# A change to a kernel

A Trainium2 kernel in raw Bass. Each change is traced through the code before it is run; then its result is given, and at the end why.

## The inputs

The reference program's inputs, by name, type and shape:

~~~text
x: float32 [4, 512, 128]
ctx_1024: float32 [4, 32, 128]
mask_BxSxS2_bf1: bool [4, 512, 32]
mask_BxS2_bf1: bool [4, 32]
mask_BxS2_ff1: float32 [4, 32]
L0_xattn_qkv_w: float32 [384, 128]
L0_xattn_qkv_b: float32 [384]
L0_xattn_sa_out_w: float32 [128, 128]
L0_xattn_sa_out_b: float32 [128]
L0_xattn_in_proj_w: float32 [384, 128]
L0_xattn_in_proj_b: float32 [384]
L0_xattn_mha_out_w: float32 [128, 128]
L0_xattn_mha_out_b: float32 [128]
L0_xattn_lin1_w: float32 [512, 128]
L0_xattn_lin1_b: float32 [512]
L0_xattn_lin2_w: float32 [128, 512]
L0_xattn_lin2_b: float32 [128]
L0_xattn_ln1_g: float32 [128]
L0_xattn_ln1_b: float32 [128]
L0_xattn_ln2_g: float32 [128]
L0_xattn_ln2_b: float32 [128]
L0_xattn_ln3_g: float32 [128]
L0_xattn_ln3_b: float32 [128]
L0_ffn_w_switch: float32 [128, 8]
L0_ffn_b_switch: float32 [8]
L0_ffn_w1: float32 [8, 128, 512]
L0_ffn_b1: float32 [8, 512]
L0_ffn_w2: float32 [8, 512, 128]
L0_ffn_b2: float32 [8, 128]
L1_xattn_Wq: float32 [128, 128]
L1_xattn_Wkv: float32 [128, 256]
L1_xattn_Wo: float32 [128, 128]
L1_ffn_slot_query: float32 [1, 16, 128]
L1_ffn_d_Wq: float32 [128, 128]
L1_ffn_d_Wk: float32 [128, 128]
L1_ffn_d_Wv: float32 [128, 128]
L1_ffn_d_Wo: float32 [128, 128]
L1_ffn_d_bq: float32 [128]
L1_ffn_d_bk: float32 [128]
L1_ffn_d_bv: float32 [128]
L1_ffn_d_bo: float32 [128]
L1_ffn_c_Wq: float32 [128, 128]
L1_ffn_c_Wk: float32 [128, 128]
L1_ffn_c_Wv: float32 [128, 128]
L1_ffn_c_Wo: float32 [128, 128]
L1_ffn_c_bq: float32 [128]
L1_ffn_c_bk: float32 [128]
L1_ffn_c_bv: float32 [128]
L1_ffn_c_bo: float32 [128]
L1_ffn_e_ln_g: float32 [16, 128]
L1_ffn_e_ln_b: float32 [16, 128]
L1_ffn_e_W1: float32 [16, 128, 512]
L1_ffn_e_b1: float32 [16, 512]
L1_ffn_e_Wg: float32 [16, 128, 512]
L1_ffn_e_bg: float32 [16, 512]
L1_ffn_e_W2: float32 [16, 512, 128]
L1_ffn_e_b2: float32 [16, 128]
L2_xattn_Wq: float32 [64, 128]
L2_xattn_Wk: float32 [64, 128]
L2_xattn_Wv: float32 [64, 128]
L2_xattn_Wout: float32 [128, 64]
L2_ffn_w_g: float32 [128, 8]
L2_ffn_c_fc: float32 [8, 128, 512]
L2_ffn_c_proj: float32 [8, 512, 128]
L3_xattn_wq: float32 [128, 128]
L3_xattn_bq: float32 [128]
L3_xattn_wk: float32 [128, 128]
L3_xattn_bk: float32 [128]
L3_xattn_wv: float32 [128, 128]
L3_xattn_bv: float32 [128]
L3_xattn_wo: float32 [128, 128]
L3_xattn_bo: float32 [128]
L3_ffn_router_w: float32 [8, 128]
L3_ffn_w1: float32 [8, 128, 256]
L3_ffn_b1: float32 [8, 256]
L3_ffn_w2: float32 [8, 256, 128]
L3_ffn_b2: float32 [8, 128]
~~~

## The kernel

This version passes the check below. Parts that the changes do not touch are left out, as marked.

~~~python
from contextlib import ExitStack
import numpy as np
import concourse.bass as bass
from concourse import mybir
ALU = mybir.AluOpType
ACT = mybir.ActivationFunctionType
AX = mybir.AxisListType
F32 = mybir.dt.float32
BF16 = mybir.dt.bfloat16
F32R = mybir.dt.float32r
U8 = mybir.dt.uint8
U32 = mybir.dt.uint32
P = 128
B = 4
S = 512
D = 128
NK = 32
C = S // P
E = 8
SE = 16
SLOTS = 16
EPS = 1e-5
CAP0 = int(0.5 * B * S / E)
# ... lines 24 to 29 stand in the diff
    "L1": dict(H=2, nk=NK, dh=64, scale=64 ** -0.5),
    "CB": dict(H=16, nk=SLOTS, dh=8, scale=8 ** -0.5),
    "L2": dict(H=1, nk=NK, dh=64, scale=64 ** -0.5),
    "L3": dict(H=16, nk=NK, dh=8, scale=8 ** -0.5),
}
for _a in ATT.values():
    _a["PD"] = _a["H"] * _a["dh"]
    _a["R"] = _a["H"] * _a["nk"]
    _a["RB"] = min(P, _a["R"])
    _a["G"] = _a["R"] // _a["RB"]
    _a["hb"] = _a["RB"] // _a["nk"]
    _a["cpu"] = min(C, 512 // _a["R"])
    _a["nu"] = C // _a["cpu"]
    _a["at_once"] = 2
BY_DIM = ("L0", "CB", "L3")
def attention(n):
    a = ATT[n]
    return ([("score", n, u) for u in range(a["nu"])] + [("maxima", n)]
            + [("prob", n, g) for g in range(0, a["G"], a["at_once"])] + [("mix", n)])
def folded(n):
    return [("fscore", n), ("fsoft", n), ("turn", "soft", ATT[n]["H"], None, None), ("fout", n)]
def banks_used(q):
    return ATT[q[1]]["at_once"] if q[0] == "prob" else 1 if q[0] == "up" else 0
SEQ0 = [("stats", None, "x"), ("scale", "xn"), ("fuse",), ("turn", "xn", D, None, None), ("keys",), ("out", "L0so"),
        ("stats", "out", "r"), ("scale", "xn"), ("turn", "xn", D, "1", "mo"), ("heads",), ("project", "L0q"),
        *attention("L0"),
        ("out", "L0o"),
        ("stats", "out", "r"), ("scale", "xn"), ("turn", "xn", D, "2", "l2"), *[("up", f) for f in range(4)], ("down",),
        ("stats", "out", "r"), ("scale", "x3"), ("gain",), ("stats", "x3", "x"), ("scale", "xs"),
        ("turn", "xs", D, None, None), ("router", "wr0"),
        ("choose", "m0"), ("count", "m0"), ("place", "m0")]
SEQ1 = [("stats", "m0", "x"), ("scale", "xn"), ("turn", "xn", D, None, None), *folded("L1"),
        ("stats", "out2", "x"), ("scale", "xn"), ("turn", "xn", D, None, "CB"), ("project", "Dk"), ("values",),
        ("dscore", 0), ("dscore", 1), ("dturn", 0), ("dturn", 1), ("daverage",)]
SEQ2 = [("project", "CBq"), *attention("CB"), ("out", "CBo"),
        ("stats", "out", "x"), ("scale", "xn"), ("turn", "xn", D, None, None), *folded("L2"),
        ("stats", "out2", "x"), ("scale", "xs"), ("turn", "xs", D, None, None), ("router", "wr2"),
        ("choose", "m2"), ("count", "m2"), ("place", "m2")]
SEQ3 = [("stats", "m2", "x"), ("scale", "xn"), ("turn", "xn", D, None, "L3"), ("project", "L3q"), *attention("L3"),
        ("out", "L3o"), ("stats", "out", "x"), ("scale", "xn"), ("turn", "xn", D, None, None), ("router", "wr3")]
NORM_X3 = 4
ACT_SHARE = 2
BUSY = 14
LAST_TURN = sum(q[0] == "turn" for q in SEQ0 + SEQ1 + SEQ2 + SEQ3) - 1
TURNS_TO_SLOTS = sum(q[0] == "turn" for q in SEQ0 + SEQ1)
def wavefront(make, seq):
    stages = [make[name](*how) if name in make else None for name, *how in seq]
    for step in range(len(stages) + B - 1):
# ... lines 78 to 112 left out
    at, out = 0, {}
    for name, n in fields:
        out[name] = (at, at + n)
        at += n
    return out, at
SQ_AT, SQ_N = places(SQUARES)
COL_AT, COL_N = places(COLUMNS)
ROW_AT, ROW_N = places(ROWS)
CON_AT, CON_N = places(CONSTS)
NEG_AT, NEG_N = places(NEGS)
ROW_1 = ROW_AT["b1"][1]
def constants():
    out = np.zeros((P, CON_N), np.float32)
    p = np.arange(P)
    out[:, slice(*CON_AT["ident"])] = np.eye(P)
    out[:, slice(*CON_AT["tri"])] = p[:, None] <= p[None, :]
    out[:, slice(*CON_AT["ones"])] = 1.0
    out[:, slice(*CON_AT["first"])] = E - np.arange(E)
    out[:, slice(*CON_AT["base0"])] = CAP0 * np.arange(E) - 1 - SKIP
    out[:, slice(*CON_AT["base2"])] = CAP2 * np.arange(E) - 1 - SKIP
    out[:, slice(*CON_AT["tokid"])] = p[:, None] + P * np.arange(B * C)
    out[:, slice(*CON_AT["pos"])] = p[:, None] + P * np.arange(5)
    out[:, slice(*CON_AT["parity"])] = p[:, None] // NK % 2 == np.arange(2)
    out[:, slice(*CON_AT["chunk"])] = (p[:, None] // E) % C == np.arange(C)
    for n in BY_DIM:
        a = ATT[n]
        out[:, slice(*CON_AT[n + "_of"])] = p[:, None] // a["nk"] == np.arange(a["hb"] * a["dh"]) // a["dh"]
        sel = p[:, None] // a["nk"] == np.arange(a["hb"])
        out[:, slice(*CON_AT[n + "_sel"])] = np.where(sel, 1.0, 0.0)
    for n, a in ATT.items():
        out[:, slice(*CON_AT[n + "_dim"])] = (p[:, None] // a["dh"]) == np.arange(a["H"])
    return out
def head_signs():
    out = np.zeros((16, NEG_N), np.float32)
    for n in BY_DIM:
        a = ATT[n]
        of = np.arange(a["R"])[None, :] // a["nk"] == np.arange(a["H"])[:, None]
        out[:a["H"], slice(*NEG_AT[n])] = np.where(of, -1.0, 0.0)
    return out
def build(nc, ins, out):
    ctx = ExitStack()
    with ctx:
        def sb(name, shape, dt=F32):
            return ctx.enter_context(nc.sbuf_tensor(name, shape, dt))
        def under(name, shape):
            with nc.sbuf_tensor(name, shape, F32R) as t:
                return t
# ... lines 160 to 168 stand in the diff
        xT = sb("xT", [P, B, S])
        qTR = under("qTR", [P, B, S])
        qT = sb("qT", [P, B, S])
        bigR = under("bigR", [P, 4, B, S])
        big = sb("big", [P, 4, B, S])
        qR = bigR[:, 3, :, :]
        mT = bigR[0:16, 3, :, :]
        sq = sb("sq", [P, SQ_N])
        wout2 = sb("wout2", [64, D])
        col = sb("col", [P, COL_N])
        row = sb("row", [P, ROW_N])
        con = sb("con", [P, CON_N])
        mask_tok = sb("mask_tok", [P, B * C, NK], U8)
        mask2 = sb("mask2", [P, B, NK], U8)
        mask3 = sb("mask3", [P, B, NK])
        mask3c = sb("mask3c", [P, B])
        b2m0 = sb("b2m0", [E, D])
        b2m3 = sb("b2m3", [P, D])
        moe_r = under("moe_r", [P, E, 1024])
        moe_w = sb("moe_w", [P, E, 1024])
        RING = 5
        SLOT_BUFS = 10
        ring_r = under("ring_r", [P, RING, 3 * 512])
        ring = sb("ring", [P, RING, 3 * 512])
        sqrow = sb("sqrow", [P, D])
        lng = sb("lng", [P, D])
        lnb = sb("lnb", [P, D])
        KB, KR, VB = {}, {}, {}
        NL0, NL2 = B * ATT["L0"]["R"], B * NK
        kvR = under("kvR", [P, B, ATT["L3"]["R"]])
        kv = sb("kv", [P, NL0 + B * D])
        kr = sb("kr", [P, NL0], F32R)
        by_b = lambda ap: ap.rearrange("p (b r) -> p b r", b=B)
        for n in ("L0", "CB"):
            a = ATT[n]
            KB[n] = by_b(kv[:, 0:B * a["R"]])
            KR[n] = by_b(kr[:, 0:B * a["R"]])
            VB[n] = kv[:, NL0:NL0 + B * D].rearrange("p (b w) -> p b w", b=B)
        KR["L3"] = kvR
        KF = {n: sb("kf_" + n, [P, B, ATT[n]["R"]]) for n in ("L1", "L2")}
        VF = {"L1": sb("vf_L1", [P, B, D]), "L2": sb("vf_L2", [P, B, 2 * D])}
        rz = sb("rz", [P, S])
        ring_flat = ring[:, :, :].rearrange("p a b -> p (a b)")
        w3 = moe_w[:, 0:E // 2, :].rearrange("p a (c n) -> p (a c) n", c=2)
        w1_high = {"m2": ring_r[:, :, :].rearrange("p a b -> p (a b)")[:, 0:E * 512].rearrange("p (e n) -> p e n", e=E),
                   "m3": moe_r[:, E // 2:E // 2 + E // 4, :].rearrange("p a (c n) -> p (a c) n", c=4)}
        w1_low = {"m2": moe_r[:, :, 0:512],
# ... lines 216 to 230 left out
        madd2 = sb("madd2", [P, B, NK])
        m3c = sb("m3c", [P, B])
        m3r = sb("m3r", [P, B, NK], F32R)
        row0_r = sb("row0_r", [P, 1], F32R)
        neg = sb("neg", [P, NEG_N], F32R)
        lg = sb("lg", [P, B * C, E])
        lg2 = sb("lg2", [P, B * C, E])
        ga = sb("ga", [P, B * C, E])
        gb = sb("gb", [P, 2 * B * C, E])
        gt = sb("gt", [P, B * C, E])
        oh = sb("oh", [P, 2 * B * C, E], BF16)
        tri = sb("tri", [P, P], BF16)
        ones = sb("ones", [P, P], BF16)
        negmean = sb("negmean", [P, B * C])
        gm = sb("gm", [P, B * C])
        gs = sb("gs", [P, B * C])
        gate = sb("gate", [P, B * C, E])
        slot = sb("slot", [P, 2 * B * C])
        have = sb("have", [P, 2 * B * C])
        wgt = sb("wgt", [P, 2 * B * C])
        to_slot = sb("to_slot", [P, 2 * B * C], U32)
        first_n = sb("first_n", [P, E])
        dest_f = sb("dest_f", [P, 2, 5])
        dest = sb("dest", [P, 2 * E * 5], U32)
        zero = sb("zero", [P, D + 1])
        drop = sb("drop", [P, B * C])
        gateT = r_[:, 0:P]
        b2_blocks = rep[:, :, :]
        qblk = sb("qblk", [P, SE, SLOTS])
        dqT = sb("dqT", [P, SLOTS])
        dm = sb("dm", [P, B, 2])
        dsum = sb("dsum", [P, B, 2])
        drs = sb("drs", [P, B, 2])
        pair = rep[:, 0:2, :].rearrange("p a (h s) -> p (a h) s", s=SLOTS)
        attT = sb("attT", [P, P])
        orow = vr[:, 1, :]
        hrow = vr[:, 0, :]
        eb2 = sb("eb2", [P, D])
        oT = sb("oT", [P, B, SLOTS])
        flat = big[:, :, :, :].rearrange("p a b n -> p (a b n)")
        neg_in = flat[0:16, 0:NEG_N]
        hTm = xn[:, 0:8, :].rearrange("p a b -> p (a b)")[:, 0:QK * QT]
        uTm = flat[:, 0:4 * QK * QT].rearrange("p (f n) -> p f n", f=4)
        uu, gg, eu, eg, eb1, ebg = (flat[:, 4096 + 512 * j:4608 + 512 * j] for j in range(6))
        xg = flat[:, 0:1290].rearrange("p (g n) -> p g n", g=2)
        xgT = flat[:, 1290:2570].rearrange("p (g n) -> p g n", g=2)
        xg_high = bigR[:, :, :, :].rearrange("p a b n -> p (a b n)")[:, 1290:2570].rearrange("p (g n) -> p g n", g=2)
        xg_low = xTR[:, :, :].rearrange("p a b -> p (a b)")[:, 0:1280].rearrange("p (g n) -> p g n", g=2)
# ... lines 279 to 286 stand in the diff
        ld_vo = sem("ld_vo")
        ld_w = sem("ld_w")
        ld_w2 = sem("ld_w2")
        ld_c = sem("ld_c")
        ld_r0, ld_r = sem("ld_r0"), sem("ld_r")
        fuse_mm, fused = sem("fuse_mm"), sem("fused")
        ld_s = sem("ld_s")
        ld_m0 = sem("ld_m0")
        ld_m2 = sem("ld_m2")
        ld_m3 = sem("ld_m3")
        ld_e = [sem(f"ld_e{i}") for i in range(SLOT_BUFS)]
        zeroed, cleared = sem("zeroed"), sem("cleared")
        idx_ready, sent = sem("idx_ready"), sem("sent")
        g_ld = [sem("g_ld0"), sem("g_ld1")]
        gT_m, gT_s = sem("gT_m"), sem("gT_s")
        gy_mm, gy_sb = sem("gy_mm"), sem("gy_sb")
        gy_st = [sem("gy_st0"), sem("gy_st1")]
        def tile_sems(name):
            return [sem(f"{name}{t}") for t in range(B)]
        ld_x = tile_sems("ld_x")
        back = tile_sems("back")
        stored = sem("stored")
        dve_chain, pool_chain = sem("dve_chain"), sem("pool_chain")
        negs, masks, minus_half, res_ready = sem("negs"), sem("masks"), sem("minus_half"), sem("res_ready")
        var_ready, rstd_ready = tile_sems("var_ready"), tile_sems("rstd_ready")
        tok_ready, turned, xT_ready = sem("tok_ready"), sem("turned"), sem("xT_ready")
        qR_ready = sem("qR_ready")
        proj_mm, proj_ready = sem("proj_mm"), sem("proj_ready")
        out_mm = sem("out_mm")
        kv_rep, k_mm, k_sb, v_mm, v_sb, kv_ready = (sem(n) for n in ("kv_rep", "k_mm", "k_sb", "v_mm", "v_sb", "kv_ready"))
        s_mm, s_max = tile_sems("s_mm"), tile_sems("s_max")
        m_turned, mT_ready = sem("m_turned"), sem("mT_ready")
        blk_mm, blk_sb = tile_sems("blk_mm"), tile_sems("blk_sb")
        av_mm = sem("av_mm")
        f_mm, f_sb, f_exp = sem("f_mm"), sem("f_sb"), sem("f_exp")
        z_mm, mixed = sem("z_mm"), sem("mixed")
        h_mm, h_act, y_mm, y_used = sem("h_mm"), sem("h_act"), sem("y_mm"), sem("y_used")
        lg_mm, oh_ready, cum_mm = sem("lg_mm"), sem("oh_ready"), sem("cum_mm")
        gate_e, gate_ep, gate_ready, gT_mm, gT_sb, gb_mm = (sem(n) for n in ("gate_e", "gate_ep", "gate_ready", "gT_mm", "gT_sb", "gb_mm"))
        dq_mm, qblk_ready, dv_mm, dv_sb, da_mm, att_ready = (
            sem(n) for n in ("dq_mm", "qblk_ready", "dv_mm", "dv_sb", "da_mm", "att_ready"))
        dmax, dnorm, dp_mm, dp_sb = (tile_sems(n) for n in ("dmax", "dnorm", "dp_mm", "dp_sb"))
        nm_ready, tok_act = sem("nm_ready"), sem("tok_act")
        kb_ready, kr_ready, b3_in, split = sem("kb_ready"), sem("kr_ready"), sem("b3_in"), sem("split")
        x_high, x_low = sem("x_high"), sem("x_low")
        x3_dve, x3_gain = sem("x3_dve"), sem("x3_gain")
        o_var, o_rstd = sem("o_var"), sem("o_rstd")
        slot_mm, slot_rows, slot_zero, e_h, e_silu, ey_use, ld_eb = (
# ... lines 335 to 345 left out
        def bc(ap, shape, axes):
            for i in axes:
                ap = ap.unsqueeze(i)
            return ap.to_broadcast(shape)
        units0 = {"m0": 0, "m2": 4 * E}
        done0 = {"m0": 0, "m2": E}
        cols = lambda c: slice(P * c, P * c + P)
        KV = {"L0": 0, "CB": 1, "L3": 2}
        vf_t = {"L1": rep[:, :, :].rearrange("p b (c h k) -> p b c h k", c=2, h=2),
                "L2": vr[0:64, :, :].rearrange("p b (c k) -> p b c k", c=C)}
        keys_in = V("ctxT", 0, B * NK)
        block = ctx.enter_context(nc.Block())
        def by_expert(ap):
            return ap.rearrange("p (k m) -> p k m", m=QT)[:, :, 0:P].rearrange("p k (j c) -> p k j c", c=32)[:, :, :, 0:B]
        def slot_cols(ap, order):
            return ap.rearrange(f"p (j k b) -> p {order}", j=4, b=B)
        def slot_w(q):
            i = q % SLOT_BUFS
            return ring[:, i, :] if i < RING else moe_w[:, :, :].rearrange("p a b -> p (a b)")[:, 1536 * (i - RING):1536 * (i - RING + 1)]
        EY_ALL = 2 * SE // 3 + QK
        PLACED = {"m0": dict(cap=CAP0, eg=4, ranks=1), "m2": dict(cap=CAP2, eg=1, ranks=2)}
        for a in PLACED.values():
            a["nb"] = a["cap"] // P
            a["n"] = E
            a["steps"] = a["cap"] // P
            a["groups"] = a["n"] // a["eg"]
            a["gb"] = a["nb"] * a["eg"]
            a["pieces"] = 1 if a["cap"] <= 512 else 2
            a["N"] = a["cap"] // a["pieces"]
        def soft(name, t):
            return big[:, 0, t, 0:C * ATT[name]["R"]].rearrange("p (c h k) -> p c h k", c=C, h=ATT[name]["H"])
        def probs_T(t, c):
            return big[:, 2:4, t, :].rearrange("p g (c n) -> p g c n", c=C)[:, :, c, :]
        def moe_load(sp, name, w, F, done):
            for e in range(E):
                sp.dma_start(w[:, e, 0:F], ins[name + "w1"][e]).then_inc(done, 16)
                sp.dma_start(w[:, e, F:2 * F].rearrange("p (c n) -> p c n", n=D),
                             ins[name + "w2"][e].rearrange("(c p) n -> p c n", p=P)).then_inc(done, 16)
        def stores(name, experts):
            before = 0 if name == "m0" else 16 * PLACED["m0"]["nb"] * E // 2
            return before + 16 * PLACED[name]["nb"] * experts
        @block.sync
        def _(sp):
            for t in range(B):
                sp.dma_start(x[:, C * t:C * t + C, :], ins["x"][t].rearrange("(c p) d -> p c d", p=P)).then_inc(ld_x[t], 16)
            sp.dma_start(row[:, 0:ROW_1], ins["row"][:, 0:ROW_1].to_broadcast([P, ROW_1])).then_inc(ld_r0, 16)
            sp.dma_start(sq[:, SQ_AT["L0q"][0]:SQ_AT["L0o"][1]], ins["sq"][:, SQ_AT["L0q"][0]:SQ_AT["L0o"][1]]).then_inc(ld_w, 16)
            sp.dma_start(row[:, ROW_1:], ins["row"][:, ROW_1:].to_broadcast([P, ROW_N - ROW_1])).then_inc(ld_r, 16)
            sp.dma_start(neg_in, ins["neg"]).then_inc(ld_r, 16)
            sp.dma_start(sq[:, SQ_AT["L0o"][1]:], ins["sq"][:, SQ_AT["L0o"][1]:]).then_inc(ld_w2, 16)
            sp.dma_start(wout2[:, :], ins["wout2"]).then_inc(ld_w2, 16)
            moe_load(sp, "m0", moe_w, 512, ld_m0)
# ... lines 398 to 404 stand in the diff
            sp.dma_start(mask2[:, :, :], ins["mask2"].to_broadcast([P, B * NK]).rearrange("p (b k) -> p b k", b=B)).then_inc(ld_s, 16)
            sp.dma_start(mask3[:, :, :], ins["mask3"].to_broadcast([P, B * NK]).rearrange("p (b k) -> p b k", b=B)).then_inc(ld_s, 16)
            sp.dma_start(mask3c[:, :], ins["mask3c"]).then_inc(ld_s, 16)
            sp.dma_start(b2m0[:, :], ins["m0b2"]).then_inc(ld_s, 16)
            sp.dma_start(b2m3[:, :], ins["m3b2"]).then_inc(ld_s, 16)
            sp.dma_start(sqrow[:, :], ins["sqrow"]).then_inc(ld_s, 16)
            sp.dma_start(lng[:, :], ins["lng"]).then_inc(ld_s, 16)
            sp.dma_start(lnb[:, :], ins["lnb"]).then_inc(ld_s, 16)
            sp.dma_start(eb2[:, :], ins["eb2"]).then_inc(ld_s, 16)
            def slot_load(q):
                for j in range(3 * q, 3 * q + 3):
                    w = slot_w(q)[:, 512 * (j % 3):512 * (j % 3) + 512]
                    if j < 2 * SE:
                        sp.dma_start(w, ins[("ew1", "ewg")[j // 4 % 2]][4 * (j // 8) + j % 4]).then_inc(ld_e[q % SLOT_BUFS], 16)
                    else:
                        sp.dma_start(w.rearrange("p (c n) -> p c n", c=4),
                                     ins["ew2"][j - 2 * SE].rearrange("(c p) n -> p c n", p=P)).then_inc(ld_e[q % SLOT_BUFS], 16)
            def placed_traffic(name, k):
                a = PLACED[name]
                g0 = 0 if name == "m0" else PLACED["m0"]["groups"]
                sp.wait_ge(sent, 16 * B * C * (1 if name == "m0" else 3))
                for g in range(a["groups"]):
                    if g >= 2:
# ... lines 428 to 434 stand in the diff
                    for q in range(a["ranks"]):
                        rows = slice(q * B * S + t * S, q * B * S + (t + 1) * S)
                        sp.dma_start(yg[:, q, C * t:C * t + C, :], res_d[name][rows, :].rearrange("(c p) d -> p c d", p=P)).then_inc(back[t], 16)
            for q in range(RING):
                slot_load(q)
            placed_traffic("m0", 0)
            for q in range(RING, SLOT_BUFS):
                slot_load(q)
            sp.wait_ge(att_ready, B)
            sp.dma_start(eb1, ins["eb1"]).then_inc(ld_eb, 16)
            sp.dma_start(ebg, ins["ebg"]).then_inc(ld_eb, 16)
            for q in range(SLOT_BUFS, SE):
                sp.wait_ge(ey_use, q - SLOT_BUFS + 1)
                slot_load(q)
            sp.wait_ge(ey_use, EY_ALL)
            moe_load(sp, "m2", moe_w, 512, ld_m2)
            placed_traffic("m2", 1)
            moe_load(sp, "m3", w3, 256, ld_m3)
            for t in range(B):
                sp.wait_ge(y_used, E * B + t + 1)
                sp.dma_start(out[t].rearrange("(c p) d -> p c d", p=P), x[:, C * t:C * t + C, :]).then_inc(stored, 16)
            sp.wait_ge(stored, 16 * B)
        @block.tensor
        def _(pe):
            mm = nc.tensor.matmul
            n = dict(turn=0, proj=0, smax=0, att=0, blk=0, g=0, h=0, normed=0, after_average=0, mix=0)
            source = {"xn": xn, "xs": xs}
            wq = {"L0q": W("L0q"), "Dk": W("Dk"), "CBq": W("CBq"), "L3q": W("L3q")}
            wout = {"L0so": W("L0v"), "L0o": W("L0o"), "CBo": W("CBo"), "L3o": W("L3o")}
            wr = {k: W(k) for k in ("wr0", "wr2", "wr3")}
            def turn(src, width, affine, fold):
                k = n["turn"]
                n["turn"] += 1
                normed = None if n["after_average"] else n["normed"] - 1
                n["after_average"] = 0
                def stage(t):
                    pe.wait_ge(tok_ready, 4 * k + t + 1)
                    if normed is not None:
                        pe.wait_ge(tok_act, 4 * normed + t + 1)
                    if k == 0 and t == 0:
                        pe.wait_ge(ld_c, 16)
                    if k == 0 and t == B - 1:
                        pe.wait_ge(k_sb, 1)
                        pe.wait_ge(v_sb, 1)
                    for c in range(width if src == "soft" else C):
                        from_ = big[:, 0, t, cols(c)] if src == "soft" else source[src][:, C * t + c, 0:width]
                        last = nc.tensor.transpose(ps[2 * t][:, cols(c)], from_, ident)
# ... lines 482 to 528 left out
            def score(name, u):
# ... lines 530 to 533 left out
                def stage(t):
# ... lines 535 to 542 left out
                    for i in range(cpu):
                        o = ps[2 * t + u % 2][:, i * R:(i + 1) * R]
                        if name == "L3":
                            mm(o, row0_r[:, :].to_broadcast([P, P]), bc(m3r[:, t, :], [P, H, NK], [1]), start=True, stop=False)
# ... lines 547 to 558 left out
            def prob(name, g0):
# ... lines 560 to 563 left out
                rows = PD // a["G"]
                def stage(t):
# ... lines 566 to 571 left out
                    for g in range(g0, g0 + m):
                        mine = slice(rows * g, rows * (g + 1))
# ... lines 574 to 666 left out
            def count(name):
                k = 0 if name == "m0" else 1
                def stage(t):
# ... lines 670 to 672 left out
                    for c in range(C * t + C - 1):
                        later = min(C, C * t + C - 1 - c)
                        last = mm(o[:, (C - later) * E:], ones[:, :], bc(oh[:, c, :], [P, later, E], [1]),
# ... lines 676 to 725 left out
            def count_second():
                nb = B * C
                for c in range(nb):
                    mm(ps[2][:, 0:(nb + 1) * E], ones[:, :], bc(oh[:, c, :], [P, nb + 1, E], [1]), start=c == 0, stop=False)
# ... lines 730 to 732 left out
                for c in range(nb - 1):
                    last = mm(o[:, (c + 1) * E:], ones[:, :], bc(oh[:, nb + c, :], [P, nb - 1 - c, E], [1]),
                              start=False, stop=c == nb - 2)
                last.then_inc(cum_mm, 1)
            def keep_busy(bank, times):
                for _ in range(times):
                    mm(bank[:, :], ones[:, :], bc(tri[:, :], [P, C, P], [1]), start=True, stop=True)
# ... lines 740 to 743 left out
            def placed(name, k, loaded, bias, prepares):
                a = PLACED[name]
                nb, gb, eg, N = a["nb"], a["gb"], a["eg"], a["N"]
                if name == "m2":
                    pe.wait_ge(idx_ready, 2 * B)
                    count_second()
                pe.wait_ge(idx_ready, B if name == "m0" else 2 * B + 1)
                if name == "m0":
# ... lines 752 to 756 left out
                pe.wait_ge(sent, 16 * (B * C if name == "m0" else 3 * B * C))
# ... lines 758 to 760 left out
                if name == "m2":
                    pe.wait_ge(split, 8)
                def turn_group(g):
                    done = sum(1 for q in range(g + 1) if q % 2 == g % 2) + sum(1 for q in range(g0) if q % 2 == g % 2)
                    pe.wait_ge(g_ld[g % 2], 16 * done)
# ... lines 766 to 771 left out
                def hidden(i):
                    g, e = i // eg, i
                    pe.wait_ge(gT_s, g0 + g + 1)
                    at = (i % eg) * a["cap"]
                    for f in range(4):
                        for j in range(a["pieces"]):
# ... lines 778 to 781 left out
                            if name == "m2":
# ... lines 783 to 791 left out
                def results(i, units):
                    e = i
                    pe.wait_ge(h_act, units)
                    for b in range(nb):
                        q = i * nb + b
                        if q >= 2 or name == "m2":
# ... lines 798 to 888 left out
            placed("m0", 0, ld_m0, b2m0, [])
# ... lines 890 to 894 left out
            placed("m2", 1, ld_m2, None, ["L3"])
# ... lines 896 to 900 left out
        def _(act):
# ... lines 902 to 973 left out
            def scale(where):
# ... lines 975 to 977 left out
                dst = {"xn": xn, "xs": xs, "x3": xn}[where]
# ... lines 979 to 1001 left out
            def placed(name, k, fn, bias):
                a = PLACED[name]
                for i in range(a["n"]):
                    e = i
                    if i >= 2 or name == "m2":
                        act.wait_ge(gy_mm, done0[name] + (a["steps"] * (i - 1) if i else -1))
                    if name == "m2" and i == 1:
# ... lines 1009 to 1037 left out
            placed("m0", 0, ACT.Relu, "m0b1")
# ... lines 1039 to 1046 left out
            placed("m2", 1, ACT.Gelu, None)
# ... lines 1048 to 1051 left out
        def _(dve):
# ... lines 1053 to 1061 left out
            def stats(added, dst):
# ... lines 1063 to 1067 left out
                def stage(t):
# ... lines 1069 to 1071 left out
                    if added == "out":
# ... lines 1073 to 1076 left out
                        before = d[:, tt, :] if out_k else bc(ROW("so_b"), [P, C, D], [1])
# ... lines 1078 to 1099 left out
            def scale(where):
                k = n["norm"]
                src = r if (where == "xn" and k in (2, 3)) or where == "x3" else x
                dst = {"xn": xn, "xs": xs, "x3": xn}[where]
                def stage(t):
# ... lines 1105 to 1111 left out
                    if where == "xs":
                        i = v.tensor_copy(xs[:, chunks(t), D], K("tokid")[:, chunks(t)])
# ... lines 1114 to 1137 left out
            def fscore(name):
                n["smax"] += 1
                smax, H = n["smax"], ATT[name]["H"]
                def stage(t):
                    dve.wait_ge(s_mm[t], smax)
                    s_ = ps[2 * t + 1][:, 0:C * ATT[name]["R"]].rearrange("p (c h k) -> p c h k", c=C, h=H)
                    mask = bc(madd_t[:, t, :, :], [P, C, H, NK], [2]) if name == "L1" else bc(madd2[:, t, :], [P, C, H, NK], [1, 1])
# ... lines 1145 to 1147 left out
                    v.tensor_tensor(soft(name, t), soft(name, t), bc(top, [P, C, H, NK], [3]), ALU.subtract).then_inc(s_max[t], 1)
                return stage
            def fsoft(name):
                f, H = n["soft"], ATT[name]["H"]
                n["soft"] += 1
                def stage(t):
# ... lines 1154 to 1157 left out
                    v.tensor_tensor(soft(name, t), soft(name, t), bc(total, [P, C, H, NK], [3]), ALU.mult).then_inc(tok_ready, 1)
# ... lines 1159 to 1170 left out
            def router(name):
                k = n["lg"]
                n["lg"] += 1
                def stage(t):
                    dve.wait_ge(lg_mm, 4 * k + t + 1)
                    s_ = ps[2 * t + 1][:, 0:C * E].rearrange("p (c e) -> p c e", e=E)
                    if name == "wr0":
                        link(v.tensor_tensor(lg[:, chunks(t), :], s_, bc(ROW("sw_b"), [P, C, E], [1]), ALU.add))
# ... lines 1179 to 1200 left out
            def daverage():
                def stage(t):
# ... lines 1203 to 1205 left out
                    link(v.tensor_tensor(pair[:, :, :], ps[2 * t][:, 0:2 * P].rearrange("p (h s) -> p h s", h=SE),
                                         bc(K("CB_dim"), [P, SE, SLOTS], [2]), ALU.mult))
# ... lines 1208 to 1211 left out
            def first_largest(src, dst, kk):
                m = kk.stop - kk.start
                link(v.tensor_reduce(gm[:, kk], src, AX.X, ALU.max))
                link(v.tensor_tensor(gt[:, kk, :], src, bc(gm[:, kk], [P, m, E], [2]), ALU.is_equal))
                link(v.tensor_tensor(gt[:, kk, :], gt[:, kk, :], bc(K("first"), [P, m, E], [1]), ALU.mult))
                link(v.tensor_reduce(gs[:, kk], gt[:, kk, :], AX.X, ALU.max))
                v.tensor_tensor(dst, gt[:, kk, :], bc(gs[:, kk], [P, m, E], [2]), ALU.is_equal).then_inc(oh_ready, 1)
            def places(counted, kk, capacity, base):
# ... lines 1220 to 1223 left out
                link(v.tensor_tensor(g, counted, bc(K(base), [P, m, E], [1]), ALU.add))
# ... lines 1225 to 1231 left out
            def place(name):
                k = 0 if name == "m0" else 1
                def stage(t):
                    dve.wait_ge(cum_mm, 4 * k + t + 1)
                    places(ps[2 * t][:, 0:C * E].rearrange("p (c e) -> p c e", e=E), chunks(t), PLACED[name]["cap"],
                           "base0" if name == "m0" else "base2")
                return stage
            def prepared(name):
# ... lines 1240 to 1252 left out
                RB, PD = a["RB"], a["PD"]
# ... lines 1254 to 1256 left out
                if b:
                    v.tensor_tensor(o, i_, bc(ROW(b)[0:RB, :], [RB, B, PD], [1]), ALU.add).then_inc(v_sb, 1)
# ... lines 1259 to 1285 left out
            def fold_weights():
# ... lines 1287 to 1291 left out
                for c in range(2):
                    v.tensor_tensor(vf_t["L1"][:, :, c, :, :], bc(part(1, P), [P, B, 2, NK], [2]),
                                    bc(K("L1_dim"), [P, B, 2, NK], [1, 3]), ALU.mult)
                v.tensor_copy(vf_t["L2"], bc(part(3, 64), [64, B, C, NK], [2])).then_inc(f_sb, 1)
# ... lines 1296 to 1304 left out
            def second_largest():
                v.scalar_tensor_tensor(out=lg2[:, :, :], in0=oh[:, 0:nb, :], scalar=-BIG, in1=lg[:, :, :],
                                       op0=ALU.mult, op1=ALU.add)
                v.tensor_tensor(ga[:, :, :], lg[:, :, :], bc(gm[:, :], [P, nb, E], [2]), ALU.subtract).then_inc(gate_e, 1)
                n["two"] += 1
            def evacuate(name, k):
                a = PLACED[name]
                nb_, gb_, eg = a["nb"], a["gb"], a["eg"]
                g0 = 0 if name == "m0" else PLACED["m0"]["groups"]
                def group(g):
# ... lines 1315 to 1317 left out
                    for j in range(0, gb_, 4):
                        m = min(4, gb_ - j)
                        piece = slice(j * P, (j + m) * P)
                        if name == "m2":
# ... lines 1322 to 1346 left out
            def fetched(name, t):
                ranks = PLACED[name]["ranks"]
                dve.wait_ge(back[t], 16 * (1 if name == "m0" else 3))
# ... lines 1350 to 1373 left out
            for c in range(nb):
                i = v.scalar_tensor_tensor(out=x[:, c, :], in0=xs[:, c, 0:D], scalar=drop[:, c:c + 1], in1=x[:, c, :],
# ... lines 1376 to 1379 left out
            v.tensor_tensor(qblk[:, :, :], bc(dqT[:, :], [P, SE, SLOTS], [1]), bc(K("CB_dim"), [P, SE, SLOTS], [2]),
# ... lines 1381 to 1390 left out
            evacuate("m0", 0)
# ... lines 1392 to 1432 left out
            places(ps[2][:, E:(nb + 1) * E].rearrange("p (c e) -> p c e", e=E), slice(nb, 2 * nb), CAP2, "base2")
# ... lines 1434 to 1436 left out
            link(v.tensor_tensor(lg2[:, :, :], lg2[:, :, :], bc(gs[:, :], [P, nb, E], [2]), ALU.mult))
# ... lines 1438 to 1442 left out
            evacuate("m2", 1)
            v.tensor_tensor(b2_blocks, bc(b2m3[:, :], [P, C, D], [1]), bc(K("chunk"), [P, C, D], [2]), ALU.mult)
# ... lines 1445 to 1455 left out
            link(v.tensor_tensor(ga[:, :, :], ga[:, :, :], bc(gs[:, :], [P, nb, E], [2]), ALU.mult))
# ... lines 1457 to 1460 left out
            v.tensor_tensor(gate[:, :, :], lg2[:, :, :], bc(gs[:, :], [P, nb, E], [2]), ALU.mult).then_inc(gate_ready, 1)
# ... lines 1462 to 1465 left out
        def _(pool):
            g_ = nc.gpsimd
# ... lines 1468 to 1474 left out
            def rstd_of(rows, t, width, done):
                tt = slice(C * t, C * t + width)
                link(g_.tensor_scalar(rstd[0:rows, tt], mv[0:rows, tt, 1], EPS, None, ALU.add))
                g_.tensor_tensor(rstd[0:rows, tt], rstd[0:rows, tt], half[0:rows, 0:width], ALU.pow).then_inc(done, 1)
            def stats(added, dst):
                n["norm"] += 1
                k = n["norm"]
                def stage(t):
# ... lines 1483 to 1485 left out
                    g_.tensor_scalar(rstd[:, tt], mv[:, tt, 1], EPS, None, ALU.add).then_inc(pool_chain, 1)
                    g_.tensor_scalar(negmean[:, tt], mv[:, tt, 0], -1.0, None, ALU.mult)
                    pool.wait_ge(pool_chain, n["chain"])
                    g_.tensor_tensor(rstd[:, tt], rstd[:, tt], half[:, :], ALU.pow).then_inc(rstd_ready[t], 1)
                    pool.wait_ge(rstd_ready[t], k)
                    g_.tensor_tensor(negmean[:, tt], negmean[:, tt], rstd[:, tt], ALU.mult).then_inc(nm_ready, 1)
                return stage
            def turn(src, width, affine, fold):
# ... lines 1494 to 1498 left out
                def stage(t):
# ... lines 1500 to 1502 left out
                    over = lambda ap: bc(ap, [P, C, D], [1])
                    if fold in ("mo", "l2"):
                        if t == 0:
                            pool.wait_ge(ld_r, 32)
                            link(g_.tensor_tensor(ROW("b" + affine), ROW("b" + affine), ROW(fold + "_b"), ALU.add))
                        link(g_.tensor_tensor(r[:, tt, :], xn[:, tt, :], over(ROW("g" + affine)), ALU.mult))
                        i = g_.tensor_tensor(r[:, tt, :], r[:, tt, :], over(ROW("b" + affine)), ALU.add)
                    else:
                        i = g_.tensor_tensor(x[:, tt, :], x[:, tt, :], over(ROW(fold + "ob")), ALU.add)
                    i.then_inc(res_ready, 1)
                residual.append(stage)
                return None
            def scale(where):
                n["scale"] += 1
            def gain():
                k = n["scale"] - 1
                def stage(t):
                    pool.wait_ge(x3_dve, t + 1)
                    pool.wait_ge(tok_act, 4 * k + t + 1)
                    tt = slice(C * t, C * t + C)
                    g_.tensor_tensor(xn[:, tt, :], xn[:, tt, :], bc(ROW("g3"), [P, C, D], [1]), ALU.mult).then_inc(x3_gain, 1)
                return stage
            def up(f):
                if f == 0:
                    return residual.pop()
                if f != 1:
                    return None
                def stage(t):
                    tt = slice(C * t, C * t + C)
                    g_.tensor_tensor(x[:, tt, :], x[:, tt, :], bc(ROW("b3"), [P, C, D], [1]), ALU.add).then_inc(b3_in, 1)
                return stage
            def maxima(name):
                if name not in ("CB", "L3"):
                    return None
                mix, w, width, loaded = ("m2", moe_w, 512, ld_m2) if name == "CB" else ("m3", w3, 256, ld_m3)
                def stage(t):
                    if t == 0:
                        pool.wait_ge(loaded, 32 * E)
                    for e in (2 * t, 2 * t + 1):
                        link(g_.tensor_copy(w1_high[mix][:, e, :], w[:, e, 0:width]))
                        g_.tensor_tensor(w1_low[mix][:, e, :], w[:, e, 0:width], w1_high[mix][:, e, :].bitcast(F32),
                                         ALU.subtract).then_inc(split, 1)
                return stage
            def router(name):
                if name != "wr3":
                    return None
                def stage(t):
                    pool.wait_ge(x_high, t + 1)
                    g_.tensor_tensor(xnR[:, t, :], xT[:, t, :], qTR[:, t, :].bitcast(F32), ALU.subtract).then_inc(x_low, 1)
# ... lines 1552 to 1558 stand in the diff
                def stage(t):
                    if t == 0:
                        pool.wait_ge(cleared, 64)
                    pool.wait_ge(idx_ready, 4 * k + t + 1)
                    for c in range(C * t, C * t + C):
                        send(name, c)
                return stage
            def repeat(name, keys):
                a = ATT[name]
                k = KV[name]
                if k >= 1:
                    pool.wait_ge(v_mm, k)
                g_.tensor_copy(rep[:, :, 0:a["RB"]].rearrange("p b (h k) -> p b h k", h=a["hb"]),
                               bc(keys, [P, B, a["hb"], a["nk"]], [2])).then_inc(kv_rep, 1)
            def keys_by_heads(name):
                a = ATT[name]
                k = KV[name]
                PD, H, nk = (a[i] for i in ("PD", "H", "nk"))
                pool.wait_ge(k_sb, k + 1)
                for b in range(B):
                    i = g_.tensor_tensor(KB[name][0:PD, b, :].rearrange("p (h k) -> p h k", h=H),
                                     bc(kts[0:PD, b * nk:(b + 1) * nk], [PD, H, nk], [1]),
                                     bc(K(name + "_dim")[0:PD, :], [PD, H, nk], [2]), ALU.mult)
                i.then_inc(kb_ready, 1)
            def values_by_heads(name):
                a = ATT[name]
                k = KV[name]
                PD, H, RB, G, dh = (a[i] for i in ("PD", "H", "RB", "G", "dh"))
                pool.wait_ge(v_sb, k + 1)
                sel = K(name + "_sel")[0:RB, :]
                over = lambda ap: ap.rearrange("p b (g h d) -> p (b g) h d", h=a["hb"], d=dh)
                i = g_.tensor_tensor(over(VB[name]), over(vr[:, :, :]), bc(sel, [P, B * G, a["hb"], dh], [1, 3]), ALU.mult)
                i.then_inc(kv_ready, 1)
            def by_heads(name):
                keys_by_heads(name)
                values_by_heads(name)
            def heads():
                return residual.pop()
            def project(name):
                return residual.pop() if name in ("Dk", "L3q") else None
            def keys():
                def stage(t):
                    if t == 0:
                        by_heads("L0")
                return stage
            make = dict(keys=keys, heads=heads, project=project, gain=gain, place=place, stats=stats, scale=scale, turn=turn, up=up, maxima=maxima, router=router)
            def deliver(name, seen):
                a = PLACED[name]
                for i in range(a["n"]):
                    for b in range(a["nb"]):
                        pool.wait_ge(gy_sb, done0[name] + i * a["nb"] + b + 1)
                        at = (40 if seen else 0) + i * a["nb"] + b
                        g_.indirect_dma_start(out=res_d[name], out_offset=bass.IndirectOffsetOnAxis(ap=dest[:, at:at + 1], axis=0),
                                              in_=ysb[:, i % 2, cols(b)], in_offset=None, bounds_check=a["ranks"] * B * S - 1,
                                              oob_is_err=False).then_inc(gy_st[i % 2], 16)
            g_.memset(zero[:, 0:D], 0.0)
            g_.memset(zero[:, D:D + 1], SKIP).then_inc(zeroed, 1)
            g_.memset(attT[:, :], 0.0).then_inc(zeroed, 1)
            g_.memset(half[:, :], -0.5).then_inc(minus_half, 1)
            pool.wait_ge(minus_half, 1)
            pool.wait_ge(ld_c, 32)
            repeat("L0", heads_in)
            wavefront(make, SEQ0)
            deliver("m0", 0)
            wavefront(make, SEQ1)
            pool.wait_ge(turned, 4 * TURNS_TO_SLOTS)
            g_.memset(hTm[:, :], 0.0).then_inc(slot_zero, 1)
            pool.wait_ge(o_var, 1)
            rstd_of(P, 0, 1, o_rstd)
            pool.wait_ge(slot_rows, 1)
            g_.memset(uTm[:, :, :], 0.0).then_inc(slot_zero, 1)
            pool.wait_ge(slot_rows, 6)
            repeat("CB", oT[:, :, :])
            by_heads("CB")
            repeat("L3", heads_in)
            wavefront(make, SEQ2)
            pool.wait_ge(idx_ready, 2 * B + 1)
            for j in range(B * C, 2 * B * C):
                send("m2", j)
            pool.wait_ge(sent, 16 * 3 * B * C)
            by_heads("L3")
            deliver("m2", 1)
            wavefront(make, SEQ3)
def kernel(**inputs):
    import concourse.bacc as _bacc
    from concourse.bass_utils import run_bass_kernel_spmd as _run
    i = {k: np.asarray(v) for k, v in inputs.items()}
    T = lambda a: a.T
    rows_of = lambda a: np.concatenate([a[j * P:(j + 1) * P] for j in range(a.shape[0] // P)], axis=1)
    qkv, inp = i["L0_xattn_qkv_w"], i["L0_xattn_in_proj_w"]
    wkv = i["L1_xattn_Wkv"]
    squares = {
        "L0v": qkv[256:384], "L0so": T(i["L0_xattn_sa_out_w"]), "L0q": T(inp[0:128]), "L0k": T(inp[128:256]),
        "L0mv": T(inp[256:384]), "L0o": T(i["L0_xattn_mha_out_w"]), "L0l1": T(i["L0_xattn_lin1_w"]),
        "L0l2": rows_of(T(i["L0_xattn_lin2_w"])),
        "L1q": T(i["L1_xattn_Wq"]), "L1k": wkv[:, 0:128], "L1v": wkv[:, 128:256], "L1o": i["L1_xattn_Wo"],
        "L2q": np.concatenate([i["L2_xattn_Wq"], np.zeros((64, D), np.float32)]), "L2k": T(i["L2_xattn_Wk"]), "L2v": T(i["L2_xattn_Wv"]),
        "L3q": T(i["L3_xattn_wq"]), "L3k": T(i["L3_xattn_wk"]), "L3v": T(i["L3_xattn_wv"]), "L3o": T(i["L3_xattn_wo"]),
        "Dq": i["L1_ffn_d_Wq"], "Dk": i["L1_ffn_d_Wk"], "Dv": i["L1_ffn_d_Wv"], "Do": i["L1_ffn_d_Wo"],
        "CBq": i["L1_ffn_c_Wq"], "CBk": i["L1_ffn_c_Wk"], "CBv": i["L1_ffn_c_Wv"], "CBo": i["L1_ffn_c_Wo"],
        "wr0": i["L0_ffn_w_switch"], "wr2": i["L2_ffn_w_g"], "wr3": T(i["L3_ffn_router_w"]),
    }
    on_p = lambda a: a.reshape(-1, P).T
    ib = i["L0_xattn_in_proj_b"]
    columns = {
# ... lines 1664 to 1672 left out
    rows = {
# ... lines 1674 to 1681 left out
    given = {
# ... lines 1683 to 1685 left out
        "row": np.concatenate([rows[k] for k, _ in ROWS])[None, :],
# ... lines 1687 to 1698 left out
    for name, a in given.items():
        a = np.ascontiguousarray(a)
        arrays[f"in_{name}"] = a
        ins[name] = nc.dram_tensor(f"in_{name}", a.shape, mybir.dt.from_np(a.dtype), kind="ExternalInput").ap()
    out = nc.dram_tensor("out_x", (B, S, D), F32, kind="ExternalOutput").ap()
# ... lines 1704 to 1706 left out
~~~

## The check

Each version is built for the chip and then run in the instruction-level simulator with its race detector on. The run must end, and the outputs must be finite and agree with the reference within bounds. A version can fail by a data race, a semaphore race, a deadlock, NaN or inf, wrong values, a read of memory that it has not written, or a refusal by the build. The simulator fills memory that was never written with NaN and refuses most reads of bytes that still belong to an earlier tile.

## Change 1, to the kernel above

~~~diff
--- before.py
+++ after.py
@@ -24,6 +24,7 @@
 CAP2 = int(2 * 1.25 * B * S / E)
 CAP2 += CAP2 % 2
 SKIP = 1e6
+PITCH = 144
 BIG = 1e30
 ATT = {
     "L0": dict(H=8, nk=NK, dh=16, scale=16 ** -0.5),
@@ -160,9 +161,9 @@
         def sem(name):
             return ctx.enter_context(nc.semaphore(name))
         x = sb("x", [P, B * C, D])
-        r_ = sb("r", [P, B * C * (D + 1)])
+        r_ = sb("r", [P, B * C * (D + 1) + PITCH - D - 1])
         r = r_[:, 0:B * C * D].rearrange("p (a d) -> p a d", d=D)
-        xs = r_[:, :].rearrange("p (a d) -> p a d", d=D + 1)
+        xs = r_[:, 0:B * C * (D + 1)].rearrange("p (a d) -> p a d", d=D + 1)
         xnR = under("xnR", [P, B, S])
         xn = sb("xn", [P, B * C, D])
         xTR = under("xTR", [P, B, S])
@@ -279,8 +280,8 @@
         hid = flat[:, 2570:7690].rearrange("p (g f n) -> p g f n", g=2, f=4)
         yg = flat[:, 0:4096].rearrange("p (k c d) -> p k c d", k=2, c=B * C)
         ysb = qT[:, :, :].rearrange("p a b -> p (a b)")[:, 0:1280].rearrange("p (g n) -> p g n", g=2)
-        tok_d = {"m0": nc.dram_tensor("tok0", (E * CAP0, D + 1), F32, kind="Internal").ap(),
-                 "m2": nc.dram_tensor("tok2", (E * CAP2, D + 1), F32, kind="Internal").ap()}
+        tok_d = {"m0": nc.dram_tensor("tok0", (E * CAP0, PITCH), F32, kind="Internal").ap(),
+                 "m2": nc.dram_tensor("tok2", (E * CAP2, PITCH), F32, kind="Internal").ap()}
         res_d = {"m0": nc.dram_tensor("res0", (B * S, D), F32, kind="Internal").ap(),
                  "m2": nc.dram_tensor("res2", (2 * B * S, D), F32, kind="Internal").ap()}
         ps = [ctx.enter_context(nc.psum_tensor(f"ps{i}", [P, 512], F32)) for i in range(8)]
@@ -398,7 +399,7 @@
             sp.wait_ge(zeroed, 1)
             for name, a in PLACED.items():
                 nb = E * a["nb"]
-                sp.dma_start(tok_d[name].rearrange("(p b) d -> p b d", b=nb), bc(zero[:, :], [P, nb, D + 1], [1])).then_inc(cleared, 16)
+                sp.dma_start(tok_d[name][:, 0:D + 1].rearrange("(p b) d -> p b d", b=nb), bc(zero[:, :], [P, nb, D + 1], [1])).then_inc(cleared, 16)
                 nb = a["ranks"] * B * C
                 sp.dma_start(res_d[name].rearrange("(p b) d -> p b d", b=nb), bc(zero[:, 0:D], [P, nb, D], [1])).then_inc(cleared, 16)
             sp.dma_start(mask_tok[:, :, :], ins["mask"].rearrange("b (c p) k -> p (b c) k", p=P)).then_inc(ld_s, 16)
@@ -428,7 +429,7 @@
                         sp.wait_ge(gT_s, g0 + g - 1)
                     rows = slice(g * a["gb"] * P, (g + 1) * a["gb"] * P)
                     sp.dma_start(xg[:, g % 2, 0:a["gb"] * (D + 1)].rearrange("p (b d) -> p b d", d=D + 1),
-                                 tok_d[name][rows, :].rearrange("(b p) d -> p b d", p=P)).then_inc(g_ld[g % 2], 16)
+                                 tok_d[name][rows, 0:D + 1].rearrange("(b p) d -> p b d", p=P)).then_inc(g_ld[g % 2], 16)
                 for i in range(2):
                     sp.wait_ge(gy_st[i], stores(name, (a["n"] + 1 - i) // 2))
                 for t in range(B):
@@ -1552,7 +1553,7 @@
                 return stage
             def send(name, j):
                 g_.indirect_dma_start(out=tok_d[name], out_offset=bass.IndirectOffsetOnAxis(ap=to_slot[:, j:j + 1], axis=0),
-                                      in_=xs[:, j % (B * C), :], in_offset=None, bounds_check=E * PLACED[name]["cap"] - 1,
+                                      in_=r_[:, j % (B * C) * (D + 1):j % (B * C) * (D + 1) + PITCH], in_offset=None, bounds_check=E * PLACED[name]["cap"] - 1,
                                       oob_is_err=False).then_inc(sent, 16)
             def place(name):
                 k = 0 if name == "m0" else 1
~~~

### Trace

1. The diff, hunk by hunk.
- Hunk 1: new constant `PITCH = 144`; with `D = 128`, `D + 1 = 129`, so 15 extra columns.
- Hunk 2: `r_` grows by `PITCH - D - 1` = 15 columns; `xs` becomes a view of its first `B * C * (D + 1)` columns.
- Hunk 3: DRAM tensors `tok0` and `tok2` get rows of 144 in place of 129.
- Hunk 4: the clearing DMA on `sp` (semaphore `cleared`) writes only columns `0:D + 1` of `tok_d`.
- Hunk 5: the gather into `xg` (semaphores `g_ld`) reads only columns `0:D + 1` of `tok_d`.
- Hunk 6: `send` reads 144 columns of `r_` starting at `j % 16 * 129`, in place of the 129 columns of `xs[:, j % 16, :]` (semaphore `sent`).

2. Shapes of `r_`. `B * C` = 16. The old width is 16 × 129 = 2064; the new width is 2079. `r` covers columns 0 to 2047, `gateT` columns 0 to 127, `xs` columns 0 to 2063. The `xs` rearrange gives 2064 / 129 = 16 rows, the same addresses as before. `r_` grows by 60 bytes a partition; the SBUF total cannot be formed, since several allocations are left out.

3. The DRAM tensors. `CAP0` = int(0.5 × 2048 / 8) = 128, so `tok0` has 1024 rows. `CAP2` = int(2.5 × 2048 / 8) = 640, so `tok2` has 5120 rows. The row pitch becomes 576 bytes. `bounds_check=E * PLACED[name]["cap"] - 1` counts rows on axis 0, 1023 and 5119, and the row counts are unchanged.

4. The clear. `nb = E * a["nb"]` is 8 for m0 and 40 for m2: 128 × 8 = 1024 and 128 × 40 = 5120 rows, which matches step 3. The destination is `[128, nb, 129]` with steps (nb × 144, 144, 1), the source `zero` broadcast to `[P, nb, D + 1]`. Runs are 516 contiguous bytes; m2 has 5120 of them over 16 engines, 320 each, far below the 65,535 per engine that the Trainium skill gives in "DMA: Bandwidth & Descriptors". Four DMAs still add 16 each, which meets `pool.wait_ge(cleared, 64)`. Columns 129 to 143 of `tok_d` stay unwritten by the clear. Does anything read them? The only printed reader is hunk 5.

5. The gather. For m0, `gb` = 1 × 4 = 4 and `groups` = 2: rows 0 to 511, then 512 to 1023. For m2, `gb` = 5 and `groups` = 8: rows 0 to 639 first, 4480 to 5119 last, 645 columns of `xg`. The slice `[rows, 0:D + 1]` yields `[128, gb, 129]`, equal to the destination shape. The uncleared columns 129 to 143 are outside this read, so the question of step 4 ends at that slice. The wait `sp.wait_ge(sent, 16 * B * C * ...)` still counts 16 and 48 sends.

6. The source range of `send`, by hand. `j % (B * C) * (D + 1)` parses as `(j % 16) * 129`.
- j = 0: columns 0 to 143; own row 0 to 128, then columns 0 to 14 of `xs` row 1.
- j = 3: 387 to 530; the overhang 516 to 530 is `xs` row 4, which belongs to tile 1.
- j = 7: 903 to 1046; overhang in row 8, tile 2.
- j = 11: 1419 to 1562; overhang in row 12, tile 3.
- j = 15: 1935 to 2078; the overhang 2064 to 2078 is the new padding.
The last column, 2078, lies inside the 2079 columns, and the destination row is 144 wide, so the sizes agree and the access is in bounds.

7. Does the overhang of j = 3 race with the write of row 4? `send("m0", 3)` follows `pool.wait_ge(idx_ready, 4 * k + t + 1)` with t = 0, value 1. Row 4 is written in `("scale", "xs")` of tile 1. In `SEQ0` the order is scale, turn, router, choose, count, place, so place lies five stages after scale. With tiles skewed by one step, DVE has scale of tile 1 four steps before place of tile 0, and scale of tile 3 two steps before it. The DVE queue is strict FIFO, and the DVE increment of `idx_ready` would come in a later `place` stage. The share written by ScalarE is awaited in the PE `turn` by `pe.wait_ge(tok_act, 4 * normed + t + 1)`; turn of tile 1 precedes count of tile 0 on PE by two steps, and count feeds `cum_mm`, which `place` on DVE awaits. The body of `wavefront` and the increment of `idx_ready` are left out, so this order is likely and not shown in full. Later overwrites of `r_` needed the same sends finished under the old code, row by row, through `sent`, a single counter awaited at its full value by `sp` and `pe`.

8. Who writes columns 2064 to 2078 before j = 15 reads them? The three views of `r_` end at 2047 (`r`), 127 (`gateT`) and 2063 (`xs`). The printed writers include the Pool `turn` on `r[:, tt, :]`, the DVE `stats` and the `scale` of DVE and ScalarE through `r` and `xs`, and `v.tensor_copy(xs[:, chunks(t), D], ...)`, whose last element is column 15 × 129 + 128 = 2063. The Pool memsets cover `zero`, `attT`, `half`, `hTm` and `uTm`. The padding did not exist before the change, so no old line can address it through a bounded view, and the diff adds no memset or DMA into `r_`. `r_` comes from `sb`, with no `under` tensor beneath it. The 15 columns on all 128 partitions are therefore unwritten when the Pool `place` stage for t = 3 issues `send("m0", 15)`, on every schedule. The same read recurs at j = 15 and j = 31 for m2.

9. Where do those bytes go? They land in columns 129 to 143 of `tok0`, which step 5 shows are never gathered. No NaN reaches `xg`, the experts or `out`, so the output values would be unchanged. The fault is the read itself: a DMA source that includes SBUF bytes never written, which the check lists as a failure.

10. Legality. The source is `[128, 144]` fp32, contiguous, at a multiple of 4 bytes; the destination is the whole `tok_d[name]` with 144 columns, and the indirect DMA stays on GpSimd, the engine that the Trainium skill names for it in "DMA: Bandwidth & Descriptors". Nothing printed gives the build cause to refuse.

11. Weighing. The read of unwritten columns 2064 to 2078 by `send("m0", 15)` is certain on every schedule. The cross-tile race of step 7 would come earlier, at j = 3, but the stage distance points to it being ordered. A pass would need the simulator to let a DMA carry unwritten bytes to unread DRAM columns, or NaN could be reported on the way. The forecast is a failure by a read of never-written memory at the last send of m0.

Verdict before the run: it reads memory that it has not written, or goes out of bounds (chance of passing: 22 in 100).

### Result

The version read memory that it had not written, or went out of bounds.

~~~text
RuntimeError: Attempt to read data for sbuf tensor r (id: 7) accessed memory that's partially uninitialized
~~~

## Trying a fix

Step 8 found this fault: the message names `r`, the tensor whose columns 2064 to 2078 `send` reads at j = 15 and, for m2, also at j = 31. A repair must fill those columns before any send; one Pool memset ahead of `pool.wait_ge(minus_half, 1)` serves all three.

~~~diff
--- before.py
+++ after.py
@@ -1616,4 +1616,5 @@
             g_.memset(zero[:, D:D + 1], SKIP).then_inc(zeroed, 1)
             g_.memset(attT[:, :], 0.0).then_inc(zeroed, 1)
+            g_.memset(r_[:, B * C * (D + 1):], 0.0)
             g_.memset(half[:, :], -0.5).then_inc(minus_half, 1)
             pool.wait_ge(minus_half, 1)
~~~

The new memset fills 15 columns on all partitions. It stands before the `half` memset, whose increment Pool awaits, as the first `zero` memset stands before the increment that `sp` awaits. No count and no space total changes. The remaining risk is the overhang into the next tile at j = 3, 7 and 11, which rests on left-out lines and could now show as a race or another unwritten read; the stage distance makes that unlikely. Chance of passing: 86 in 100.

The patched version passed the check.

The run confirms that filling columns 2064 to 2078 ends the report; it was not run on a chip. `send` still reads those columns at j = 15, but they are written first. The patch adds no wait and gives up no part of the change. By the code shown it changes no value that reaches `out`, so it only quiets the check. The first try's "must fill those columns before any send" is too strict: of the m0 sends, j = 15 alone reads them. The pass reports no race on the overhangs at j = 3, 7 and 11, though their order rests on left-out lines.

## Why change 1 failed

The rule that decides the case comes from the check and its message: a DMA source that includes unwritten SBUF bytes fails even when their values are never used. Before the change `send` read `xs[:, j % (B * C), :]`, whose last row stopped at column 2063, inside written data.

Only the checker objects: the stray bytes land in columns 129 to 143 of `tok_d`, and the printed gather reads `[rows, 0:D + 1]`. This follows from the code; it was not run on a chip.

The trace in hindsight. Step 8, with the range of step 6 for j = 15, decided it, and both hold.

Step 7 rested on left-out lines, the body of `wavefront` and the increment of `idx_ready`. The patched version keeps the same overhang into the next `xs` row and the race detector reported nothing, so the suspected race did not show in the simulator. Step 8 covered left-out writers by the bounds of the views, which the message bears out. The result settles the doubt of step 11: the simulator refuses a DMA source with unwritten bytes even when the DRAM columns that receive them are never read.

To carry over. When a DMA source is widened to match a padded row pitch, compute the range that each row now reads, the last one included, and name the instruction that writes every added byte before that read. The check refuses the read even if the destination columns are never used.
